# A change to a kernel

A Trainium2 kernel in raw Bass. Each change is traced through the code before it is run; then its result is given, and at the end why.

## The inputs

From the reference program:

~~~python
kernel_name = 'mk_perceiver_d2_seqx_r8_da69f1'
~~~

The reference program's inputs, by name, type and shape:

~~~text
x: float32 [2, 128, 128]
ctx_1024: float32 [2, 2048, 128]
mask_Bx1xSxS2_ff0: float32 [2, 1, 128, 2048]
L0_xattn_wq: float32 [128, 16, 8]
L0_xattn_wk: float32 [128, 16, 8]
L0_xattn_wv: float32 [128, 16, 8]
L0_xattn_wo: float32 [16, 8, 128]
L0_attn_W_dq: float32 [64, 128]
L0_attn_W_uq: float32 [128, 64]
L0_attn_W_dkv: float32 [64, 128]
L0_attn_W_uk: float32 [128, 64]
L0_attn_W_uv: float32 [128, 64]
L0_attn_W_o: float32 [128, 128]
L0_ffn_W: float32 [8, 128, 128]
L0_ffn_b: float32 [8, 128]
L0_ffn_logits: float32 [8]
L0_ffn_u: float32 [8]
L1_xattn_Wq: float32 [128, 128]
L1_xattn_Wk: float32 [128, 128]
L1_xattn_Wv: float32 [128, 128]
L1_xattn_Wo: float32 [128, 128]
L1_xattn_bo: float32 [128]
L1_attn_attn_w: float32 [384, 128]
L1_attn_attn_b: float32 [384]
L1_attn_out_w: float32 [128, 128]
L1_attn_out_b: float32 [128]
L1_ffn_router_weight: float32 [16, 128]
L1_ffn_e_bias: float32 [16]
L1_ffn_gate_w: float32 [16, 64, 128]
L1_ffn_up_w: float32 [16, 64, 128]
L1_ffn_down_w: float32 [16, 128, 64]
L1_ffn_sh_gate_w: float32 [128, 128]
L1_ffn_sh_up_w: float32 [128, 128]
L1_ffn_sh_down_w: float32 [128, 128]
~~~

## The kernel

This version passes the check below. Parts that the changes do not touch are left out, as marked.

~~~python
from contextlib import ExitStack
import numpy as np
import concourse.bass as bass
from concourse import mybir
F32 = mybir.dt.float32
BF16 = mybir.dt.bfloat16
U16 = mybir.dt.uint16
U32 = mybir.dt.uint32
I32 = mybir.dt.int32
ALU = mybir.AluOpType
ACT = mybir.ActivationFunctionType
AX = mybir.AxisListType
P = 128
B = 2
H = 16
HD = P // H
SK = 2048
NP = H // 2
NN = NP * B
KB = SK // P
PARTS = 3
SLOTS = [(0, 0), (0, 1), (0, 2), (1, 0), (1, 1), (2, 0)]
K_TIMES = [sum(kp == part for kp, _ in SLOTS) for part in range(PARTS)]
K_LOADS = 2 * PARTS
K_BASE = [sum(K_TIMES[:part]) * HD for part in range(PARTS)]
HR = len(SLOTS) * HD
HOFF = 64
VW = HD + 1
VP = 32
Q_BANK = (0, 1, 4, 5)
WARM = 36
# ... lines 32 to 39 stand in the diff
E = 16
FB = E * 64 // P
FB1 = FB + 1
GROUPS = 4
SCALE = float(HD) ** -0.5
BIG = 3.0e38
# ... lines 46 to 54 stand in the diff
PK_B1_W = 256
PK_B_W = 1454
PK_C = dict(w_dq=0, w_uqT=128, w_dkv=256)
PK_C_W = 384
PK_R = dict(u=0, logits=8, bo1=16, bv=144, bout=272, ebias=400, ones=416)
PK_R_W = 544
PK_M = dict(gate=0, up=1152, down=2304)
PK_M_W = 3456
K1_BANK = (0, 1, 2, 3)
S_BANK = ((0, 1, 2, 3), (4, 5, 6, 7))
PV_BANK = (0, 4)
# ... lines 66 to 72 stand in the diff
        sems = {}
        def S(name):
            if name not in sems:
# ... lines 76 to 82 stand in the diff
        wC = sb("wC", [64, PK_C_W])
        wR = sb("wR", [1, PK_R_W])
        wM = sb("wM", [P, PK_M_W])
# ... lines 86 to 91 stand in the diff
        kparts = sb("kparts", [P, PARTS, B * SK], BF16)
        k_rest = [sb(f"k_rest{i}", [P, 512]) for i in range(4)]
        v_all = [sb(f"v_all{l}", [P, B, KB, H, VW]) for l in range(2)]
        kpair = [sb(f"kpair{i}", [P, SK], BF16) for i in range(U)]
        q_rows = sb("q_rows", [P, NP, B * P], BF16)
        q_rest = sb("q_rest", [P, B * P])
        q_parts = sb("q_parts", [P, PARTS, B * P], BF16)
# ... lines 99 to 102 left out
        probs = sb("probs", [P, 4, 512])
# ... lines 104 to 122 left out
        s_sb = sb("s_sb", [P, 2 * 4, 512])
# ... lines 124 to 139 left out
        wk_eff = sb("wk_eff", [P, P])
        wv_eff = sb("wv_eff", [P, P])
        gum = sb("gum", [1, 64])
        gidx = sb("gidx", [1, 8], U32)
# ... lines 144 to 150 stand in the diff
        r_e = sb("r_e", [P, B, E])
        r_sc = sb("r_sc", [P, B, E])
        r_scb = sb("r_scb", [P, B, E])
        r_six = sb("r_six", [P, B * GROUPS, 6])
# ... lines 155 to 165 left out
        comb_parts = sb("comb_parts", [P, B, PARTS, E], BF16)
        combT = sb("combT", [PARTS * E, B * P], BF16)
        f_t = s_sb[:, :, :].rearrange("p w n -> p (w n)")[:, 0:FB1 * 256].rearrange("p (f t) -> p f t", t=256)
        f_h = dead_v[:, 0:FB1 * 256].rearrange("p (f t) -> p f t", t=256)
        f_c = wide[:, 0:4, :].rearrange("p w (i t) -> p (w i) t", t=256)
        def A_(k, w=P):
            return wA[:, PK_A[k]:PK_A[k] + w]
# ... lines 173 to 178 left out
        ident = A_("ident")
        ones_row = R_("ones")
        sel_o = B_("sel_o", 18)
# ... lines 182 to 187 left out
        x_out = bank[:, 6, P:2 * P]
# ... lines 189 to 206 left out
        def k_bank(l, c):
            return K1_BANK[c] if l else 4 + c
        def load_head(eng, l, p, b, u, a):
            for kp in range(PARTS):
                times = K_TIMES[kp]
                row = a * HOFF + K_BASE[kp]
# ... lines 213 to 224 stand in the diff
            sp.dma_start(wA[:, 0:PK_A1_W], packA[:, 0:PK_A1_W]).then_inc(S("in_A"), 16)
            sp.dma_start(ctxT_s[:, 0:1024], ctxT[:, 0:1024]).then_inc(S("in_ctx0"), 16)
# ... lines 227 to 237 stand in the diff
                for kp in range(PARTS):
                    sp.dma_start(kscr[l, b, kp, :, :, t:t + SK // 2],
                                 kparts[:, kp, b * SK + t:b * SK + t + SK // 2]).then_inc(S(f"k_stored{b}"), 16)
            def load_k(l, p, b, u):
                for a in range(2):
                    load_head(sp, l, p, b, u, a)
            def cross_k(l, n):
                if n % NP == (l == 0 and n < NP):
                    sp.wait_ge(S(f"k_stored{n // NP}"), 16 * 2 * PARTS * (l + 1))
                if l or n >= U:
# ... lines 248 to 259 stand in the diff
            cross_k(0, 2)
            sp.dma_start(wB[:, PK_B1_W:PK_B_W], packB[:, PK_B1_W:PK_B_W]).then_inc(S("in_B"), 16)
            for n in range(3, 6):
                cross_k(0, n)
# ... lines 264 to 266 left out
            sp.dma_start(biases[:, :, :].rearrange("p k d -> p (k d)"),
                         packR[0:1, PK_R["bo1"]:PK_R["bo1"] + 3 * P].to_broadcast([P, 3 * P])).then_inc(S("in_bias"), 16)
            for n in range(8, NN):
                cross_k(0, n)
            sp.dma_start(wM[:, :], packM).then_inc(S("in_M"), 16)
            sp.dma_start(rep[:, :].bitcast(U16), rep_d).then_inc(S("in_M"), 16)
            sp.dma_start(cm[:, :, :, :].rearrange("p t c k -> p (t c k)").bitcast(U16), cm_d).then_inc(S("in_M"), 16)
            sp.wait_ge(S("idx"), 1)
            idx = sp.value_load(gidx[0:1, 0:1], min_val=0, max_val=7)
            sp.dma_start(wsel[:, :], ffnW[bass.ds(idx, 1), :, :]).then_inc(S("in_sel"), 16)
            sp.dma_start(bsel[:, :], ffnb[bass.ds(idx, 1), :].to_broadcast([P, P])).then_inc(S("in_sel"), 16)
# ... lines 278 to 286 left out
            sp.wait_ge(S("y_ready"), 2)
            sp.dma_start(out.rearrange("b t d -> t b d"), x).then_inc(S("out_done"), 16)
            sp.wait_ge(S("out_done"), 16)
        @block.gpsimd
# ... lines 291 to 297 stand in the diff
                pool.wait_ge(S("norm_var"), norms(ph))
                pool.tensor_tensor(y0[:, r], ve[:, r], mhalf[:, r], ALU.pow).then_inc(S("norm_y0"), 1)
            def clear_v(b):
# ... lines 301 to 303 left out
                pool.memset(v32[:, b, :, HD:HD + 1], 1.0).then_inc(S("v32_ones"), 1)
            def expand_q(l, b):
                pool.wait_ge(S("q_s"), 2 * l + b + 1)
                pool.tensor_tensor(qexp[:, b, :, :], q_s[:, b, :].unsqueeze(1).to_broadcast([P, 4, P]),
                                   B_("hsel", 4).unsqueeze(2).to_broadcast([P, 4, P]), ALU.mult) \
                    .then_inc(S("qexp"), 1)
            def bias_v(b):
                pool.wait_ge(S("v32"), 2 + b + 1)
                pool.wait_ge(S("in_bias"), 16)
                v = v32[:, b, :, 0:HD]
                pool.tensor_tensor(v, v, biases[:, 1, :].rearrange("p (h d) -> p h d", h=H), ALU.add) \
                    .then_inc(S("v_biased"), 1)
            def prep_k(l, c):
                pool.wait_ge(S("k_mid"), 4 * l + c + 1)
                cols = slice(c * 512, (c + 1) * 512)
                pool.tensor_tensor(kparts[:, 2, cols], k_rest[c][:, :], kparts[:, 1, cols], ALU.subtract) \
                    .then_inc(S("k_low"), 1)
            def split_q():
                q = slice(P, 2 * P)
                pool.wait_ge(S("q_full"), 2)
                pool.tensor_tensor(q_rest[:, q], q_rest[:, q], q_parts[:, 0, q], ALU.subtract).then_inc(S("q_pool"), 1)
                pool.wait_ge(S("q_pool"), 1)
                pool.tensor_copy(q_parts[:, 1, q], q_rest[:, q]).then_inc(S("q_pool"), 1)
# ... lines 327 to 329 left out
            def split_k(l, i):
                cols = slice((4 + i) * 512, (5 + i) * 512)
                done = 3 * (4 * l + i)
                pool.wait_ge(S("k_staged"), 4 * l + i + 1)
                pool.wait_ge(S("k_low"), 8 * l + 4 + i)
                if l and i == 0:
                    pool.wait_ge(S("k_stored1"), 16 * 2 * PARTS)
                pool.tensor_copy(kparts[:, 0, cols], s_sb[:, i, :]).then_inc(S("k_pool"), 1)
# ... lines 338 to 341 left out
                pool.tensor_copy(kparts[:, 1, cols], k_rest[i][:, :]).then_inc(S("k_pool"), 1)
                pool.wait_ge(S("k_pool"), done + 3)
                pool.tensor_tensor(kparts[:, 2, cols], k_rest[i][:, :], kparts[:, 1, cols], ALU.subtract) \
                    .then_inc(S("k_low"), 1)
            def cross(l):
                g0 = NN * l
                for i in range(4 - K_LATE[l]):
                    split_k(l, i)
                for n in range(NN):
# ... lines 351 to 355 left out
                    pool.tensor_copy(m3[:, :, HR], negm[n % 2][:, :]).then_inc(S("m_high"), 1)
# ... lines 357 to 372 left out
            pool.tensor_copy(ident_b[:, :], ident).then_inc(S("idents"), 1)
            for c in range(4):
                prep_k(0, c)
            pool.wait_ge(S("m_zero"), 2)
# ... lines 377 to 392 left out
                pool.wait_ge(S("f_inner"), f + 1)
                pool.wait_ge(S("f_weight"), 1)
                pool.tensor_tensor(f_h[:, f, :], f_h[:, f, :], f_c[:, f, :], ALU.mult).then_inc(S("f_scaled"), 1)
# ... lines 396 to 401 stand in the diff
                ins.then_inc(S("act_link"), 1)
                act.wait_ge(S("act_link"), chain[0])
            def copy(dst, src, scale=1.0):
                return act.activation(dst, src, ACT.Copy, scale=scale)
            def prep_k(l, c):
                act.wait_ge(S("k_proj"), 4 * l + c + 1)
                if l and c == 0:
                    act.wait_ge(S("k_stored0"), 16 * 2 * PARTS)
                copy(kparts[:, 0, c * 512:(c + 1) * 512], bank[:, k_bank(l, c), :]).then_inc(S("k_high"), 1)
            def stage_k(l, i):
                act.wait_ge(S("k_ramp"), 4 * l + i + 1)
                copy(s_sb[:, i, :], bank[:, EARLY_BANK[l][i], :]).then_inc(S("k_staged"), 1)
            def prep_v(l, c):
                act.wait_ge(S("v_proj"), 8 * l + c + 1)
                copy(v_all[l][:, c // 4, c % 4 * 4:c % 4 * 4 + 4, :, 0:HD],
                     bank[:, V_BANK[l][c], :].rearrange("p (k h d) -> p k h d", k=4, h=H)).then_inc(S("v_copied"), 1)
            def norm(ph, src=bank[:, 0, 0:256]):
                act.wait_ge(S("norm_xnTp"), turns(ph))
                r = span(ph)
                copy(xnT[:, r.start * P:r.stop * P], src, -0.5).then_inc(S("norm_xnT"), 1)
# ... lines 422 to 433 left out
            def query(l):
                act.wait_ge(S("q_proj"), l + 1)
                copy(q_parts[:, 0, :], bank[:, 1, 0:256], SCALE).then_inc(S("q_high"), 1)
# ... lines 437 to 440 left out
            def cross(l):
                g0 = NN * l
                def put_qe(n):
                    act.wait_ge(S("qe_rows"), g0 + n + 1)
                    copy(q_exp[n % 2][:, :], bank[:, 6, 0:P]).then_inc(S("qe_put"), 1)
                def take_o(n):
                    act.wait_ge(S("pv_done"), 4 * (g0 + n + 1))
                    copy(o_sb[n % 2][:, :], bank[:, 7, 0:P]).then_inc(S("o_taken"), 1)
                def exp_unit(n, j):
                    act.wait_ge(S("b_done"), 8 * (g0 + n) + j + 1)
                    if j % 2 == 0 and 4 * (g0 + n) + j // 2 >= 2:
                        act.wait_ge(S("pv_done"), 4 * (g0 + n) + j // 2 - 1)
                    act.activation(probs[:, j % 4, :], bank[:, 4 + j % 2, :], ACT.Exp).then_inc(S("exp_done"), 1)
                def take_x(n):
                    act.wait_ge(S("x_made"), x_before(l, n) + 1)
                    if n == 9:
                        copy(oT[:, 0:P], x_out).then_inc(S("x_taken"), 1)
                    elif n == 12:
                        copy(xnT[:, 0:P], x_out, -0.5).then_inc(S("x_taken"), 1)
                    elif n == 13:
                        half_q(l, 0, x_out).then_inc(S("q_s"), 1)
                    elif n == 14:
                        half_k(l, 0, x_out).then_inc(S("k_s"), 1)
                    else:
                        half_v(l, 0, x_out).then_inc(S("v32"), 1)
                def fold(step):
                    act.wait_ge(S("fold_p"), step)
                    if step == 1:
                        copy(v_eff[:, :], bank[0:64, 7, P:2 * P])
                        copy(w_gT[:, :], bank[:, 7, 2 * P:3 * P])
                        copy(w_g[:, :], bank[:, 7, 3 * P:4 * P]).then_inc(S("fold_c"), 1)
                    elif step == 2:
                        copy(k_effT[:, :], bank[0:64, 6, P:2 * P])
                        copy(wv_eff[:, :], bank[:, 6, 2 * P:3 * P]).then_inc(S("fold_c"), 1)
                    else:
# ... lines 476 to 491 stand in the diff
                for n in range(NN):
                    for j in range(8):
                        exp_unit(n, j)
# ... lines 495 to 498 left out
                        if l and j == 3 and n < NP:
                            act.wait_ge(S("q_piece"), n + 1)
                            copy(q_rows[:, n, P:2 * P], x_out).then_inc(S("q_pieced"), 1)
# ... lines 502 to 508 left out
            def self_attention(l):
                def exp_fill(b):
                    act.wait_ge(S("s_neg"), 2 * l + b + 1)
                    act.activation(e_fill[:, b, :].rearrange("p (g j) -> p g j", g=4),
                                   s_max_of(b), ACT.Exp,
                                   bias=B_("fill", 1)).then_inc(S("e_fill"), 1)
                def exp_group(b, g):
                    act.wait_ge(S("st_done"), 8 * l + 4 * b + g + 1)
                    act.activation(s_sb[:, 4 * b + g, :], bank[:, S_BANK[b][g], :], ACT.Exp).then_inc(S("s_exp"), 1)
                def flat(b):
                    act.wait_ge(S("pv_self"), 8 * l + 4 * b + 4)
                    copy(o_flat[:, b, :], bank[:, PV_BANK[b], :]).then_inc(S("o_flat2"), 1)
                act.wait_ge(S("oT_p"), l + 1)
                copy(oT[:, P:2 * P], bank[:, 4, 0:P]).then_inc(S("oT"), 1)
# ... lines 523 to 531 left out
                copy(s_row[:, 0, :, :].rearrange("p j q -> p (j q)"), bank[:, S_BANK[0][3], :]).then_inc(S("s_row"), 1)
# ... lines 533 to 541 left out
                if l == 0:
                    prep_v(1, 1)
                if l:
                    for b in range(B):
                        act.wait_ge(S("attT_p"), b + 1)
                        copy(attT[:, b * P:(b + 1) * P], bank[:, (3, 6)[b], 0:P]).then_inc(S("attT"), 1)
            act.wait_ge(S("in_R"), 16)
            link(act.activation(gum[:, 0:8], R_("u", 8), ACT.Ln))
# ... lines 550 to 573 stand in the diff
            norm("n2a", bank[:, 0, 0:P])
            stage_k(1, 1)
            prep_v(1, 2)
            norm("n2b", bank[:, 0, P:2 * P])
            prep_v(1, 3)
            norm("n3a", bank[:, 0, 0:P])
            act.wait_ge(S("q_proj"), 2)
            copy(q_parts[:, 0, 0:P], bank[:, 1, 0:P], SCALE).then_inc(S("q_high"), 1)
            stage_k(1, 2)
            act.wait_ge(S("q_placed"), 2)
            copy(q_rows[:, 0:4, 0:P].rearrange("p (g i) q -> p g i q", g=2),
                 bank[:, 0:2, 0:2 * P].rearrange("p g (i q) -> p g i q", i=2)).then_inc(S("q_rows"), 1)
            norm("n3b", bank[:, 6, 0:P])
            stage_k(1, 3)
# ... lines 588 to 591 left out
            act.activation(r_e[:, :, :], bank[:, 1, 0:2 * E].rearrange("p (b e) -> p b e", b=B),
                           ACT.Exp, scale=-1.0).then_inc(S("r_exp"), 1)
# ... lines 594 to 599 left out
            copy(combT[:, :], bank[0:PARTS * E, 3, 0:256]).then_inc(S("combT"), 1)
            silu(8)
            act.wait_ge(S("rep_done"), 1)
            copy(f_c[:, 0:2, :], bank[:, r_bank(0), :].rearrange("p (i t) -> p i t", i=2)).then_inc(S("f_weight"), 1)
        @block.vector
        def _(dve):
# ... lines 606 to 611 left out
            for i in range(2):
                V.memset(m_rows[i][:, :], 0.0).then_inc(S("m_zero"), 1)
                V.memset(v_all[i][:, :, :, :, HD:VW], 1.0).then_inc(S("v_zero"), 1)
# ... lines 615 to 622 left out
            def variance(ph):
                r = span(ph)
                V.tensor_scalar(ve[:, r], mv[:, r, 1], EPS, None, ALU.add).then_inc(S("norm_var"), 1)
# ... lines 626 to 647 left out
            def add_out(l, b, src):
                link(V.tensor_tensor(x[:, b, :], src, x[:, b, :], ALU.add))
            def expand_k(l, b):
                dve.wait_ge(S("k_s"), 2 * l + b + 1)
                V.tensor_tensor(kexp[:, b, :, :], k_s[:, b, :].unsqueeze(1).to_broadcast([P, 4, P]),
                                B_("hsel", 4).unsqueeze(2).to_broadcast([P, 4, P]), ALU.mult).then_inc(S("kexp"), 1)
            def divide(l, b):
                dve.wait_ge(S("o_heads"), NN * l + NP * (b + 1))
                V.reciprocal(o_rec[:, b, :], heads_ps(b)[:, :, HD]).then_inc(S("o_rec"), 1)
                dve.wait_ge(S("o_rec"), B * l + b + 1)
                V.tensor_tensor(onorm[:, b, :].rearrange("p (h d) -> p h d", h=H), heads_ps(b)[:, :, 0:HD],
                                o_rec[:, b, :].unsqueeze(2).to_broadcast([P, H, HD]), ALU.mult) \
                    .then_inc(S("o_div"), 1)
            def prep_k(l, c):
                k = 4 * l + c
                cols = slice(c * 512, (c + 1) * 512)
# ... lines 664 to 671 stand in the diff
                link(V.scalar_tensor_tensor(q_rest[:, q], bank[:, 1, q], SCALE, q_parts[:, 0, q],
                                            ALU.mult, ALU.subtract))
                link(V.tensor_copy(q_parts[:, 1, q], q_rest[:, q]))
                V.tensor_tensor(q_parts[:, 2, q], q_rest[:, q], q_parts[:, 1, q], ALU.subtract) \
                    .then_inc(S("q_split"), 1)
            def choose():
                dve.wait_ge(S("gum_lse"), 1)
                link(V.tensor_scalar(gum[:, 36:44], gum[:, 16:24], gum[:, 33:34], None, ALU.subtract))
                dve.wait_ge(S("gum_ln"), 1)
                link(V.tensor_tensor(gum[:, 44:52], gum[:, 36:44], gum[:, 8:16], ALU.subtract))
                link(V.max(gum[:, 52:60], gum[:, 44:52]))
                V.max_index(gidx[:, :], gum[:, 52:60], gum[:, 44:52]).then_inc(S("idx"), 1)
            def put_rows(l, k):
                dve.wait_ge(S("q_placed"), l + 1)
                V.tensor_copy(q_rows[:, 2 * k:2 * k + 2, :],
                              bank[:, Q_BANK[k], :].rearrange("p (i q) -> p i q", i=2)).then_inc(S("q_rows2"), 1)
            def cross(l):
                g0 = NN * l
                def maxima(n, w):
                    dve.wait_ge(S("a_done"), 4 * (g0 + n) + w + 1)
                    V.tensor_reduce(mx[n % 2][:, w, :], bank[:, 2 * (w % 2):2 * (w % 2) + 2, :], AX.X, ALU.max) \
                        .then_inc(S("max_done"), 1)
                def negate(n):
                    dve.wait_ge(S("max_done"), 4 * (g0 + n + 1))
                    if g0 + n >= 2:
                        dve.wait_ge(S("m_rows"), g0 + n - 1)
                    V.tensor_reduce(negm[n % 2][:, :], mx[n % 2][:, :, :].rearrange("p w a -> p a w"), AX.X, ALU.max,
                                    negate=True).then_inc(S("neg_done"), 1)
                if l:
                    dve.wait_ge(S("q_placed"), 2)
                    V.tensor_copy(q_rows[:, 4:8, 0:P].rearrange("p (g i) q -> p g i q", g=2),
                                  bank[:, 4:6, 0:2 * P].rearrange("p g (i q) -> p g i q", i=2)).then_inc(S("q_rows2"), 1)
# ... lines 704 to 708 left out
                for n in range(NN):
# ... lines 710 to 719 left out
                    if l and n == 4:
                        add_bias(biases[:, 0, :], lambda: dve.wait_ge(S("in_bias"), 16))
                        V.tensor_scalar(bq_s[:, :], B_("bq", 1), SCALE, None, ALU.mult).then_inc(S("bq_s"), 1)
                    if n == 8:
                        divide(l, 0)
                    elif n == 10:
                        dve.wait_ge(S("x_made"), x_before(l, n) + 1)
                        V.tensor_tensor(x[:, 0, :], x_out, x[:, 0, :], ALU.add).then_inc(S("x_taken"), 1)
# ... lines 728 to 740 left out
            def self_attention(l, within=None):
# ... lines 742 to 802 left out
                else:
                    for b in range(B):
                        dve.wait_ge(S("att_out"), b + 1)
                        link(V.tensor_tensor(x[:, b, :], bank[:, PV_BANK[b], 0:P], x[:, b, :], ALU.add))
                        stats(b)
            dve.wait_ge(S("in_R"), 16)
            link(V.tensor_reduce(gum[:, 34:35], R_("logits", 8), AX.X, ALU.max))
            V.tensor_scalar(gum[:, 16:24], R_("logits", 8), gum[:, 34:35], None, ALU.subtract) \
                .then_inc(S("gum_shift"), 1)
            def gum_sum():
                dve.wait_ge(S("gum_exp"), 1)
                V.tensor_reduce(gum[:, 32:33], gum[:, 24:32], AX.X, ALU.add).then_inc(S("gum_sum"), 1)
            dve.wait_ge(S("in_A"), 16)
            norm("n0", gum_sum)
            for c in range(4):
                prep_k(0, c)
            query(0)
# ... lines 820 to 829 stand in the diff
            def add_bias(bias, ready):
                ready()
                link(V.tensor_tensor(x[:, :, :], x[:, :, :], bias.unsqueeze(1).to_broadcast([P, B, P]), ALU.add))
            self_attention(0)
            def add_choice(ph, b):
                dve.wait_ge(S("norm_xn"), rows_of(ph, b))
                link(V.tensor_tensor(x[:, b, :], x[:, b, :], bsel[:, :], ALU.add))
            def add_ff(b):
                dve.wait_ge(S("ff_out"), b + 1)
                link(V.tensor_tensor(x[:, b, :], bank[:, (1, 4)[b], 0:P], x[:, b, :], ALU.add))
# ... lines 840 to 858 left out
            V.tensor_tensor(r_scb[:, :, :], r_sc[:, :, :],
                            bank[:, 1, 64:64 + E].unsqueeze(1).to_broadcast([P, B, E]), ALU.add).then_inc(S("r_biased"), 1)
# ... lines 861 to 906 left out
            for b in range(B):
                dve.wait_ge(S("down_done"), 1)
                V.tensor_tensor(x[:, b, :], bank[:, b, 0:P], x[:, b, :], ALU.add).then_inc(S("y_ready"), 1)
        @block.tensor
        def _(pe):
            T = nc.tensor
            def mm(out_, lhsT, rhs, start=True, stop=True, **kw):
                return T.matmul(out_, lhsT=lhsT, rhs=rhs, start=start, stop=stop, **kw)
            def keep_clock(o, n):
                for _ in range(n):
                    mm(bank[:, o, :], ident_b[:, :], selq[:, 0:512])
            def prep_k(l, c):
# ... lines 919 to 929 stand in the diff
            def v_tile(out_, l, t):
                return mm(out_, ctxT_s[:, t * P:(t + 1) * P], WV[l])
            def prep_v(l, c):
                used = [i for i in range(c) if V_BANK[l][i] == V_BANK[l][c]]
                if used:
                    pe.wait_ge(S("v_copied"), 8 * l + used[-1] + 1)
                for i in range(4):
                    last = v_tile(bank[:, V_BANK[l][c], i * P:(i + 1) * P], l, 4 * c + i)
                last.then_inc(S("v_proj"), 1)
            def transpose_xn(ph):
                keep_clock(*KEEP_NORM[ph])
                for b in range(B):
                    pe.wait_ge(S("norm_xn"), rows_of(ph, b))
                    last = T.transpose(bank[:, 0, b * P:(b + 1) * P], xn[:, b, :], ident)
# ... lines 944 to 949 left out
            def mask(b, t, groups):
# ... lines 951 to 957 left out
            def query():
                mm(bank[:, 1, 0:256], WQ[0], xnT[:, :]).then_inc(S("q_proj"), 1)
            def half_query(b, o, c=0):
                pe.wait_ge(S("norm_xnT"), turns(("n3a", "n3b")[b]))
                mm(bank[:, o, c:c + P], WQ[1], xnT[:, b * P:(b + 1) * P]).then_inc(S("q_proj"), 1)
            def half_turn(ph, out_):
                b = HALVES[ph][0]
                pe.wait_ge(S("norm_xn"), rows_of(ph, b))
                T.transpose(out_, xn[:, b, :], ident).then_inc(S("norm_xnTp"), 1)
# ... lines 967 to 995 left out
            def cross(l, masked):
                g0 = NN * l
# ... lines 998 to 1022 left out
                def fold(step):
                    if step == 1:
                        pe.wait_ge(S("in_C"), 32)
                        pe.wait_ge(S("v_copied"), 7)
# ... lines 1027 to 1033 left out
                    else:
                        pe.wait_ge(S("fold_c"), 2)
                        last = mm(x_out, C_("w_dkv"), k_effT[:, :])
                    last.then_inc(S("fold_p"), 1)
                def put_exp(n):
                    pe.wait_ge(S("m_rows"), g0 + n + 1)
                    if g0 + n:
                        pe.wait_ge(S("qe_put"), g0 + n)
# ... lines 1042 to 1046 left out
                        wait_x(n)
                    if l and 1 <= n <= NP:
                        pe.wait_ge(S("q_pieced"), n)
                    mm(bank[:, 6, 0:P], m_rows[n % 2][:, :], ident_b[:, :], stop=False)
# ... lines 1051 to 1058 stand in the diff
                    rows, keys = slice(a * HOFF, (a + 1) * HOFF), slice(w * 512, (w + 1) * 512)
                    o = bank[:, 2 * (w % 2) + a, :]
                    last = mm(o, q_rows[rows, n % NP, (n // NP) * P:(n // NP + 1) * P], kpair[n % U][rows, keys],
                              stop=not masked)
                    if masked:
                        last = mm(o, ident, mask_s[:, n // NP, keys], start=False)
                    return last
                def b_unit(n, j):
                    k, a = j // 2, j % 2
                    rows = slice(a * HOFF, (a + 1) * HOFF)
                    if j == 0:
                        pe.wait_ge(S("qe_put"), g0 + n + 1)
                    if n == 0 and j < 2:
                        pe.wait_ge(S("v_copied"), 8 * (l + 1))
                    if 8 * (g0 + n) + j >= 2:
                        pe.wait_ge(S("exp_done"), 8 * (g0 + n) + j - 1)
# ... lines 1075 to 1081 left out
                def pv_group(n, k):
                    if k == 0 and g0 + n:
                        pe.wait_ge(S("o_taken"), g0 + n)
                    if k == 0 and g0 + n == 0:
                        pe.wait_ge(S("fold_c"), 1)
                    pe.wait_ge(S("exp_done"), 8 * (g0 + n) + 2 * k + 2)
                    for t in range(4):
                        for a in range(2):
                            row = (2 * a + t % 2) * 32
                            last = mm(bank[row:row + VW, 7, 0:P], v_all[l][:, n // NP, 4 * k + t, n % NP * 2 + a, :],
                                      probs[:, 2 * (k % 2) + a, t * P:(t + 1) * P],
                                      start=(k == 0 and t < 2), stop=(k == KB // 4 - 1 and t >= 2))
                    last.then_inc(S("pv_done"), 1)
                def heads(n):
                    if g0 + n == 0:
                        pe.wait_ge(S("in_B"), 16)
                    pe.wait_ge(S("o_taken"), g0 + n + 1)
                    mm(heads_ps(n // NP)[:, n % NP * 2:n % NP * 2 + 2, :], o_sb[n % 2][:, :], sel_o) \
# ... lines 1100 to 1108 stand in the diff
                    a_ready(n, w)
                    a_head(n, w, 0)
                    a_head(n, w, 1).then_inc(S("a_done"), 1)
# ... lines 1112 to 1120 stand in the diff
                if l == 0:
                    fold(1)
                for n in range(NN):
                    for k in range(4):
# ... lines 1125 to 1151 left out
                pe.wait_ge(S("max_done"), g0 * 4 + 4 * NN)
                if l == 0:
                    pe.wait_ge(S("k_rest1"), 4 + 4)
# ... lines 1155 to 1157 left out
            def self_attention(l):
# ... lines 1159 to 1173 left out
                def later(b, groups):
# ... lines 1175 to 1204 left out
                T.transpose(bank[:, 4, 0:P], onorm[:, 1, :], ident).then_inc(S("oT_p"), 1)
# ... lines 1206 to 1215 left out
                T.transpose(bank[:, 4, P:2 * P], xn[:, 1, :], ident).then_inc(S("norm_xnTp"), 1)
# ... lines 1217 to 1225 left out
                if l == 0:
                    pe.wait_ge(S("v_copied"), 8 + 1)
# ... lines 1228 to 1253 left out
                if l == 0:
                    prep_v(1, 1)
                else:
                    keep_clock(7, 4)
                    for b in range(B):
                        pe.wait_ge(S("att"), 3 + b)
                        T.transpose(bank[:, (3, 6)[b], 0:P], att[:, b, :], ident).then_inc(S("attT_p"), 1)
# ... lines 1261 to 1263 left out
            pe.wait_ge(S("m_zero"), 2)
# ... lines 1265 to 1267 left out
            for c in range(3):
                prep_k(0, c)
            transpose_xn("n0")
            prep_k(0, 3)
# ... lines 1272 to 1294 stand in the diff
                cross(0, True)
            with pe.Else():
                cross(0, False)
            self_attention(0)
            pe.wait_ge(S("att"), 2)
            early_k(1, 0)
            pe.wait_ge(S("v_copied"), 8 + 2)
            early_k(1, 1)
# ... lines 1303 to 1306 left out
            for c in range(2, 4):
                prep_v(1, c)
# ... lines 1309 to 1361 left out
            for b in range(B):
                last = mm(bank[0:PARTS * E, 3, b * P:(b + 1) * P], comb_parts[:, b, :, :].rearrange("p s e -> p (s e)"),
# ... lines 1364 to 1373 left out
def constants():
    one = np.uint16(0x3F80)
    selq = np.zeros((P, 2, PARTS, P), np.uint16)
    for h in range(H):
# ... lines 1378 to 1383 stand in the diff
            sel_o[t * 32 + c, t // 2, c] = 1.0
    hsel = np.zeros((P, 4), np.float32)
    qsel = np.zeros((P, 4), np.float32)
    for h in range(H):
        hsel[h * HD:(h + 1) * HD, h % 4] = 1.0
        qsel[h * HD:(h + 1) * HD, h // 4] = SCALE
    rep = np.zeros((PARTS, E, FB * P), np.uint16)
    for e in range(E):
        rep[:, e, e * 64:(e + 1) * 64] = one
    rep = rep.reshape(PARTS * E, FB * P)
    fill = np.full((P, 1), -10000.0, np.float32)
    fill[P - 1] = -BIG
    later = np.arange(P)[:, None] < np.arange(P)[None, :]
# ... lines 1397 to 1412 stand in the diff
    bq, bk, bv = (ab[:, i].reshape(P) for i in range(3))
    packB = np.concatenate([f["L0_attn_W_o"].T, f["L0_attn_W_uv"], f["L0_attn_W_uk"], f["L1_xattn_Wk"].T,
                            f["L1_xattn_Wv"].T, f["L1_xattn_Wq"].T, f["L1_xattn_Wo"].T, aq, ak, av,
                            f["L1_attn_out_w"].T, f["L1_ffn_router_weight"].T, hsel, qsel, sel_o,
                            bq[:, None], bk[:, None], fill, -fill, upper], axis=1)
    packC = np.concatenate([f["L0_attn_W_dq"], f["L0_attn_W_uq"].T, f["L0_attn_W_dkv"]], axis=1)
    packR = np.concatenate([f["L0_ffn_u"], f["L0_ffn_logits"], f["L1_xattn_bo"], bv, f["L1_attn_out_b"],
                            f["L1_ffn_e_bias"], np.ones(P, np.float32)])[None, :]
    down = np.concatenate([f["L1_ffn_down_w"].transpose(0, 2, 1).reshape(E * 64, P), f["L1_ffn_sh_down_w"].T], axis=0)
    packM = np.concatenate([f["L1_ffn_gate_w"].reshape(E * 64, P).T, f["L1_ffn_sh_gate_w"].T,
                            f["L1_ffn_up_w"].reshape(E * 64, P).T, f["L1_ffn_sh_up_w"].T,
# ... lines 1424 to 1430 stand in the diff
        a = np.ascontiguousarray(a)
        arrays["in_" + name] = a
        args.append(nc.dram_tensor("in_" + name, a.shape, mybir.dt.from_np(a.dtype), kind="ExternalInput").ap())
    out = nc.dram_tensor("out_0", (B, P, P), F32, kind="ExternalOutput").ap()
    perceiver_kernel(nc, *args, out)
    r = run_bass_kernel_spmd(nc, [arrays], core_ids=[0])
    return r.results[0]["out_0"]
~~~

## The check

Each version is built for the chip and then run in the instruction-level simulator with its race detector on. The run must end, and the outputs must be finite and agree with the reference within bounds. A version can fail by a data race, a semaphore race, a deadlock, NaN or inf, wrong values, a read of memory that it has not written, or a refusal by the build. The simulator fills memory that was never written with NaN and refuses most reads of bytes that still belong to an earlier tile.

## Change 1, to the kernel above

~~~diff
--- before.py
+++ after.py
@@ -32,8 +32,8 @@
 NORMS = ("n0", "n1a", "n1b", "n2a", "n2b", "n3a", "n3b", "n4a", "n4b", "n5")
 HALVES = dict(n1a=(0,), n1b=(1,), n2a=(0,), n2b=(1,), n3a=(0,), n3b=(1,), n4a=(0,), n4b=(1,))
 KEEP_NORM = dict(n0=(7, 0), n5=(7, 15))
-EARLY_BANK = ((2, 3, 6, 7), (2, 3, 2, 7))
-V_BANK = ((2, 3, 6, 2, 4, 5, 7, 4), (7, 3, 7, 6, 4, 5, 4, 5))
+EARLY_BANK = ((6, 7, 6, 7), (2, 3, 2, 7))
+V_BANK = ((2, 3, 6, 7, 4, 5, 4, 5), (7, 3, 7, 6, 4, 5, 4, 5))
 V_EARLY = (4, 4)
 K_LATE = (1, 4)
 U = 4
@@ -46,9 +46,9 @@
 BIGHALF = 2.0e38
 EPS = 1e-5
 ROUTED_SCALE = 2.5
-PK_A = dict(x=0, wk0=256, ident=384, wq0=512, wv0=640, wo0=768)
+PK_A = dict(x=0, wk0=256, ident=384, wq0=512, wv0=640, wo0=768, kone=896)
 PK_A1_W = 512
-PK_A_W = 896
+PK_A_W = 897
 PK_B = dict(w_oT=0, w_uv=128, w_uk=192, wk1=256, wv1=384, wq1=512, wo1=640, aq=768, ak=896, av=1024,
             aoT=1152, router=1280, hsel=1296, qsel=1300, sel_o=1304, bq=1322, bk=1323,
             fill=1324, nfill=1325, upper=1326)
@@ -66,7 +66,7 @@
 BACK_BANK = (1, 5)
 SUF_BANK = 2
 X_UNIT = (9, 10, 12, 13, 14, 15)
-def perceiver_kernel(nc, packA, packB, packC, packR, packM, ffnW, ffnb, mask, ctxT, selq_d, rep_d, cm_d, out):
+def perceiver_kernel(nc, packA, packB, packC, packR, packM, ffnW, ffnb, mask, ctxT, selq_d, selk_d, rep_d, cm_d, out):
     with ExitStack() as ctx:
         def sb(name, shape, dt=F32):
             return ctx.enter_context(nc.sbuf_tensor(name, shape, dt))
@@ -76,7 +76,6 @@
                 sems[name] = ctx.enter_context(nc.semaphore(name))
             return sems[name]
         bank = ctx.enter_context(nc.psum_tensor("bank", [P, 8, 512], F32))
-        kfirst = nc.dram_tensor("k_first_rows", (2 * HD, PARTS, SK), BF16, kind="Internal").ap()
         kscr = nc.dram_tensor("k_scratch", (2, B, PARTS, H, HD, SK), BF16, kind="Internal").ap()
         wA = sb("wA", [P, PK_A_W])
         wB = sb("wB", [P, PK_B_W])
@@ -86,6 +85,7 @@
         ctxT_s = sb("ctxT_s", [P, B * SK])
         mask_s = sb("mask_s", [P, B, SK])
         selq = sb("selq", [P, 2 * PARTS * P], BF16)
+        selk = sb("selk", [4 * HD, PARTS * P], BF16)
         rep = sb("rep", [PARTS * E, FB * P], BF16)
         ident_b = sb("ident_b", [P, P], BF16)
         cm = sb("cm", [P, 2, 4, P], BF16)
@@ -144,7 +144,7 @@
         wsel = sb("wsel", [P, P])
         bsel = sb("bsel", [P, P])
         biases = sb("biases", [P, 3, P])
-        flag_f = sb("flag_f", [P, 3])
+        flag_f = sb("flag_f", [P, 4])
         flag_i = sb("flag_i", [1, 1], I32)
         ones_sq = sb("ones_sq", [P, P])
         ones_col = ones_sq[:, 0:1]
@@ -213,12 +213,6 @@
                 src = kscr[l, b, kp, p * 2 + a:p * 2 + a + 1, :, :].rearrange("h d t -> (h d) t")
                 src = src.unsqueeze(1).to_broadcast([HD, times, SK])
                 eng.dma_start(kpair[u][row:row + times * HD, :], src).then_inc(S(f"k_loaded{u}"), 16)
-        def first_head(eng, a):
-            for kp in range(PARTS):
-                times = K_TIMES[kp]
-                row = a * HOFF + K_BASE[kp]
-                src = kfirst[a * HD:(a + 1) * HD, kp, :].unsqueeze(1).to_broadcast([HD, times, SK])
-                eng.dma_start(kpair[0][row:row + times * HD, :], src).then_inc(S("k_loaded0"), 16)
         block = ctx.enter_context(nc.Block())
         @block.sync
         def _(sp):
@@ -227,11 +221,11 @@
             sp.dma_start(wA[:, PK_A1_W:PK_A_W], packA[:, PK_A1_W:PK_A_W]).then_inc(S("in_A2"), 16)
             sp.dma_start(ctxT_s[:, 1024:2048], ctxT[:, 1024:2048]).then_inc(S("in_ctx1"), 16)
             sp.dma_start(selq[:, :].bitcast(U16), selq_d).then_inc(S("in_selq"), 16)
+            for b in range(B):
+                sp.dma_start(mask_s[:, b, :], mask[b, 0, :, :]).then_inc(S(f"in_mask{b}"), 16)
             for c in range(2, 4):
                 sp.dma_start(ctxT_s[:, c * 1024:(c + 1) * 1024], ctxT[:, c * 1024:(c + 1) * 1024]) \
                     .then_inc(S(f"in_ctx{c}"), 16)
-            for b in range(B):
-                sp.dma_start(mask_s[:, b, :], mask[b, 0, :, :]).then_inc(S(f"in_mask{b}"), 16)
             def store_k(l, b, half):
                 sp.wait_ge(S("k_low"), 8 * l + 4 * b + 2 * half + 2)
                 t = half * SK // 2
@@ -248,12 +242,8 @@
                     sp.wait_ge(S("b_done"), 8 * (NN * l + n - U + 1))
                 load_k(l, n % NP, n // NP, n % U)
             store_k(0, 0, 0)
-            sp.wait_ge(S("k_low"), 4)
-            sp.dma_start(kfirst, kparts[0:2 * HD, :, 0:SK]).then_inc(S("k_first"), 16)
             store_k(0, 0, 1)
-            sp.wait_ge(S("k_first"), 16)
-            sp.wait_ge(S("k_ones"), U)
-            first_head(sp, 0)
+            sp.wait_ge(S("k_ones"), U - 1)
             cross_k(0, 1)
             sp.dma_start(wB[:, 0:PK_B1_W], packB[:, 0:PK_B1_W]).then_inc(S("in_C"), 16)
             sp.dma_start(wC[:, :], packC).then_inc(S("in_C"), 16)
@@ -291,7 +281,7 @@
         def _(pool):
             pool.memset(mhalf[:, :], -0.5).then_inc(S("mhalf"), 1)
             two_ones = float(np.array([0x3F80, 0x3F80], np.uint16).view(np.float32)[0])
-            for i in range(U):
+            for i in range(1, U):
                 pool.memset(kpair[i][:, :].bitcast(F32), two_ones).then_inc(S("k_ones"), 1)
             def norm(ph):
                 r = span(ph)
@@ -396,6 +386,7 @@
         @block.scalar
         def _(act):
             act.dma_start(wR[:, :], packR).then_inc(S("in_R"), 16)
+            act.dma_start(selk[:, :].bitcast(U16), selk_d).then_inc(S("in_selk"), 16)
             chain = [0]
             def link(ins):
                 chain[0] += 1
@@ -476,16 +467,15 @@
                         copy(wk_eff[:, :], x_out).then_inc(S("fold_c"), 1)
                 k1_after = {(14, 7): 0, (15, 2): 1, (15, 4): 2, (15, 6): 3}
                 if l == 0:
-                    act.wait_ge(S("gum_sum"), 1)
-                    act.activation(gum[:, 33:34], gum[:, 32:33], ACT.Ln).then_inc(S("gum_lse"), 1)
-                    act.wait_ge(S("gum_lse"), 1)
-                    act.activation(gum[:, 62:63], gum[:, 33:34], ACT.Exp, scale=-1.0)
-                for c in range(V_EARLY[l], 8):
-                    if l and c == 4:
-                        act.wait_ge(S("q_proj"), 3)
-                        copy(q_parts[:, 0, P:2 * P], x_out, SCALE).then_inc(S("q_full"), 1)
-                        copy(q_rest[:, P:2 * P], x_out, SCALE).then_inc(S("q_full"), 1)
-                    prep_v(l, c)
+                    for i in range(4):
+                        stage_k(0, i)
+                        prep_v(0, 4 + i)
+                else:
+                    act.wait_ge(S("q_proj"), 3)
+                    copy(q_parts[:, 0, P:2 * P], x_out, SCALE).then_inc(S("q_full"), 1)
+                    copy(q_rest[:, P:2 * P], x_out, SCALE).then_inc(S("q_full"), 1)
+                    for c in range(4, 8):
+                        prep_v(l, c)
                 put_qe(0)
                 if l == 0:
                     fold(1)
@@ -550,24 +540,38 @@
             act.activation(gum[:, 8:16], gum[:, 0:8], ACT.Ln, scale=-1.0).then_inc(S("gum_ln"), 1)
             act.wait_ge(S("gum_shift"), 1)
             act.activation(gum[:, 24:32], gum[:, 16:24], ACT.Exp).then_inc(S("gum_exp"), 1)
+            act.wait_ge(S("gum_sum"), 1)
+            act.activation(gum[:, 33:34], gum[:, 32:33], ACT.Ln).then_inc(S("gum_lse"), 1)
+            act.wait_ge(S("gum_lse"), 1)
+            act.activation(gum[:, 62:63], gum[:, 33:34], ACT.Exp, scale=-1.0)
             for c in range(3):
                 prep_k(0, c)
             norm("n0")
             prep_k(0, 3)
             query(0)
-            for i in range(4):
-                stage_k(0, i)
+            def mid_k(c):
+                act.wait_ge(S("k_rest1"), c + 1)
+                copy(kparts[:, 1, c * 512:(c + 1) * 512], k_rest[c][:, :]).then_inc(S("k_mid"), 1)
+            def first_rows(c):
+                act.wait_ge(S("k_sel"), c + 1)
+                act.activation(kpair[0][:, c * 512:(c + 1) * 512], bank[:, k_bank(0, c), :], ACT.Identity,
+                               bias=A_("kone", 1)).then_inc(S("k_first"), 1)
+            mid_k(2)
+            mid_k(3)
+            act.wait_ge(S("in_A2"), 16)
+            first_rows(0)
             prep_v(0, 0)
+            first_rows(1)
+            prep_v(0, 1)
+            first_rows(2)
+            first_rows(3)
             act.wait_ge(S("in_mask1"), 16)
-            act.activation(probs[:, :, :].rearrange("p w n -> p (w n)"), mask_s[:, 1, :], ACT.Abs,
+            act.activation(probs[:, 0:2, :].rearrange("p w n -> p (w n)"), mask_s[:, 1, SK // 2:SK], ACT.Abs,
                            accum_out=flag_f[:, 1:2]).then_inc(S("mask1_sum"), 1)
-            act.wait_ge(S("k_ones"), U)
-            act.wait_ge(S("k_first"), 16)
-            first_head(act, 1)
             for k in range(2):
                 put_rows(0, k)
-            for c in range(1, V_EARLY[0]):
-                prep_v(0, c)
+            prep_v(0, 2)
+            prep_v(0, 3)
             cross(0)
             self_attention(0)
             stage_k(1, 0)
@@ -664,8 +668,9 @@
                 dve.wait_ge(S("k_high"), k + 1)
                 V.tensor_tensor(k_rest[c][:, :], bank[:, k_bank(l, c), :], kparts[:, 0, cols], ALU.subtract) \
                     .then_inc(S("k_rest1"), 1)
-                dve.wait_ge(S("k_rest1"), k + 1)
-                V.tensor_copy(kparts[:, 1, cols], k_rest[c][:, :]).then_inc(S("k_mid"), 1)
+                if l or c < 2:
+                    dve.wait_ge(S("k_rest1"), k + 1)
+                    V.tensor_copy(kparts[:, 1, cols], k_rest[c][:, :]).then_inc(S("k_mid"), 1)
             def query(l):
                 q = slice(0, P if l else 2 * P)
                 dve.wait_ge(S("q_high"), l + 1)
@@ -820,10 +825,13 @@
             dve.wait_ge(S("in_mask0"), 16)
             V.tensor_scalar(s_sb[:, 4:8, :].rearrange("p w n -> p (w n)"), mask_s[:, 0, :], 0.0, None, ALU.not_equal,
                             ALU.add, accum_out=flag_f[:, 0:1])
+            dve.wait_ge(S("in_mask1"), 16)
+            V.tensor_scalar(s_sb[:, 6:8, :].rearrange("p w n -> p (w n)"), mask_s[:, 1, 0:SK // 2], 0.0, None,
+                            ALU.not_equal, ALU.add, accum_out=flag_f[:, 3:4])
             dve.wait_ge(S("mask1_sum"), 1)
             V.tensor_scalar(flag_f[:, 2:3], flag_f[:, 1:2], 0.0, None, ALU.not_equal).then_inc(S("flag_rows"), 1)
             dve.wait_ge(S("flag_sum"), 1)
-            V.tensor_copy(flag_i[:, :], bank[0:1, 7, 0:1]).then_inc(S("flag"), 1)
+            V.tensor_copy(flag_i[:, :], bank[0:1, 2, 0:1]).then_inc(S("flag"), 1)
             for k in range(2, 4):
                 put_rows(0, k)
             cross(0)
@@ -919,11 +927,17 @@
                 if l == 0:
                     pe.wait_ge(S(f"in_ctx{c // 2}"), 16)
                 mm(bank[:, k_bank(l, c), :], WK[l], ctxT_s[:, c * 512:(c + 1) * 512]).then_inc(S("k_proj"), 1)
+            def first_k(c):
+                pe.wait_ge(S("k_low"), c + 1)
+                for s in range(PARTS):
+                    last = mm(bank[:, k_bank(0, c), :], selk[:, s * P:(s + 1) * P],
+                              kparts[0:4 * HD, s, c * 512:(c + 1) * 512], start=(s == 0), stop=(s == PARTS - 1))
+                last.then_inc(S("k_sel"), 1)
             def early_k(l, i):
                 if l == 0:
                     pe.wait_ge(S(f"in_ctx{2 + i // 2}"), 16)
                     if i >= 2:
-                        pe.wait_ge(S("k_rest1"), i + 1)
+                        pe.wait_ge(S("k_staged"), i - 1)
                 elif i >= 2:
                     pe.wait_ge(S("k_staged"), 4 + i - 1)
                 mm(bank[:, EARLY_BANK[l][i], :], WK[l], ctxT_s[:, (4 + i) * 512:(5 + i) * 512]).then_inc(S("k_ramp"), 1)
@@ -1051,8 +1065,10 @@
                     mm(bank[:, 6, 0:P], ident_b[:, :], q_rows[:, n % NP, (n // NP) * P:(n // NP + 1) * P], start=False) \
                         .then_inc(S("qe_rows"), 1)
                 def a_ready(n, w):
-                    if w == 0:
-                        pe.wait_ge(S(f"k_loaded{n % U}"), K_LOADS * 16 * ((g0 + n) // U + 1))
+                    if g0 + n == 0:
+                        pe.wait_ge(S("k_first"), w + 1)
+                    elif w == 0:
+                        pe.wait_ge(S(f"k_loaded{n % U}"), K_LOADS * 16 * ((g0 + n) // U + (n % U > 0)))
                     if 4 * (g0 + n) + w >= 2:
                         pe.wait_ge(S("max_done"), 4 * (g0 + n) + w - 1)
                 def a_head(n, w, a):
@@ -1100,9 +1116,6 @@
                         .then_inc(S("o_heads"), 1)
                 k1_at = {(14, 3): 0, (15, 0): 1, (15, 1): 2, (15, 2): 3}
                 pe.wait_ge(S("q_rows"), 2 + l)
-                if l == 0:
-                    pe.wait_ge(S("q_rows2"), 2)
-                    pe.wait_ge(S("v_copied"), V_EARLY[0])
                 for i, (n, w) in enumerate([(0, 0), (0, 1), (0, 2), (0, 3), (1, 0), (1, 1)]):
                     if l and i == 1:
                         pe.wait_ge(S("k_staged"), 7)
@@ -1112,9 +1125,27 @@
                     if l and i == 1:
                         half_query(1, 6, P)
                         pe.wait_ge(S("q_rows2"), 3)
-                    if 1 <= i < 5:
+                    if l and 1 <= i < 5:
                         prep_v(l, V_EARLY[l] + i - 1)
-                if l:
+                    if l == 0 and i == 0:
+                        pe.wait_ge(S("v_copied"), 4)
+                        early_k(0, 0)
+                    elif l == 0 and i == 1:
+                        pe.wait_ge(S("q_rows2"), 2)
+                        prep_v(0, 4)
+                    elif l == 0 and i == 2:
+                        early_k(0, 1)
+                    elif l == 0 and i == 3:
+                        prep_v(0, 5)
+                        early_k(0, 2)
+                    elif l == 0 and i == 4:
+                        prep_v(0, 6)
+                        early_k(0, 3)
+                    elif l == 0 and i == 5:
+                        prep_v(0, 7)
+                if l == 0:
+                    pe.wait_ge(S("k_staged"), 4)
+                else:
                     pe.wait_ge(S("q_full"), 2)
                     pe.wait_ge(S("k_staged"), 8)
                 put_exp(0)
@@ -1272,23 +1303,26 @@
             pe.wait_ge(S("norm_xnT"), turns("n0"))
             pe.wait_ge(S("in_A2"), 16)
             query()
-            for i in range(4):
-                early_k(0, i)
-            for c in range(2):
-                pe.wait_ge(S("k_staged"), c + 1)
-                prep_v(0, c)
+            pe.wait_ge(S("in_selk"), 16)
+            first_k(0)
+            prep_v(0, 0)
+            first_k(1)
+            prep_v(0, 1)
+            first_k(2)
+            first_k(3)
             pe.wait_ge(S("q_split"), 1)
-            pe.wait_ge(S("k_rest1"), 4)
             pe.wait_ge(S("in_selq"), 16)
+            pe.wait_ge(S("k_first"), 2)
+            pe.wait_ge(S("idents"), 1)
             place_q()
-            pe.wait_ge(S("k_staged"), 4)
+            pe.wait_ge(S("k_first"), 4)
             prep_v(0, 2)
+            prep_v(0, 3)
             pe.wait_ge(S("flag_rows"), 1)
-            mm(bank[0:1, 7, 0:1], flag_f[:, 0:1], ones_col, stop=False)
-            mm(bank[0:1, 7, 0:1], flag_f[:, 2:3], ones_col, start=False).then_inc(S("flag_sum"), 1)
-            pe.wait_ge(S("m_zero"), 2)
-            pe.wait_ge(S("idents"), 1)
-            prep_v(0, 3)
+            pe.wait_ge(S("v_copied"), 1)
+            mm(bank[0:1, 2, 0:1], flag_f[:, 0:1], ones_col, stop=False)
+            mm(bank[0:1, 2, 0:1], flag_f[:, 3:4], ones_col, start=False, stop=False)
+            mm(bank[0:1, 2, 0:1], flag_f[:, 2:3], ones_col, start=False).then_inc(S("flag_sum"), 1)
             pe.wait_ge(S("flag"), 1)
             entries = pe.value_load(flag_i[0:1, 0:1], min_val=0, max_val=P * B * SK)
             with pe.If(entries > 0):
@@ -1378,6 +1412,12 @@
         for kp, qp in SLOTS:
             for d in range(HD):
                 selq[h * HD + d, h // 2 % 2, qp, (h % 2) * HOFF + K_BASE[kp] + d * K_TIMES[kp] + qp] = one
+    selk = np.zeros((4 * HD, PARTS, P), np.uint16)
+    for h in range(2):
+        for kp, qp in SLOTS:
+            for d in range(HD):
+                selk[h * HD + d, kp, h * HOFF + K_BASE[kp] + d * K_TIMES[kp] + qp] = one
+    kone = np.array([[float(r % HOFF >= HR)] for r in range(P)], np.float32)
     sel_o = np.zeros((P, 2, 9), np.float32)
     for t in range(4):
         for c in range(VW):
@@ -1397,16 +1437,16 @@
     low = np.uint16(np.float32(-BIG).view(np.uint32) >> 16)
     cm = np.stack([np.where(m, low, np.uint16(0)).reshape(4, 32, P).transpose(1, 0, 2) for m in (later, later.T)], axis=1)
     cm = np.tile(cm.reshape(32, 8 * P), (4, 1)).astype(np.uint16)
-    return cm, fill, later.T.astype(np.float32), selq.reshape(P, 2 * PARTS * P), sel_o.reshape(P, 18), hsel, qsel, rep
+    return cm, fill, later.T.astype(np.float32), selq.reshape(P, 2 * PARTS * P), selk.reshape(4 * HD, PARTS * P), kone, sel_o.reshape(P, 18), hsel, qsel, rep
 def kernel(**inp):
     import concourse.bacc as bacc
     from concourse.bass_utils import run_bass_kernel_spmd
     f = {k: np.ascontiguousarray(v) for k, v in inp.items()}
-    cm, fill, upper, selq, sel_o, hsel, qsel, rep = constants()
+    cm, fill, upper, selq, selk, kone, sel_o, hsel, qsel, rep = constants()
     x = f["x"]
     ident = np.eye(P, dtype=np.float32)
     packA = np.concatenate([x[0], x[1], f["L0_xattn_wk"].reshape(P, P), ident, f["L0_xattn_wq"].reshape(P, P),
-                            f["L0_xattn_wv"].reshape(P, P), f["L0_xattn_wo"].reshape(P, P)], axis=1)
+                            f["L0_xattn_wv"].reshape(P, P), f["L0_xattn_wo"].reshape(P, P), kone], axis=1)
     aw = f["L1_attn_attn_w"].reshape(H, 3, HD, P)
     ab = f["L1_attn_attn_b"].reshape(H, 3, HD)
     aq, ak, av = (aw[:, i].reshape(P, P).T for i in range(3))
@@ -1424,7 +1464,7 @@
                             down.reshape(FB1, P, P).transpose(1, 0, 2).reshape(P, FB1 * P)], axis=1)
     ctxT = f["ctx_1024"].reshape(B * SK, P).T
     ins = dict(packA=packA, packB=packB, packC=packC, packR=packR, packM=packM, ffnW=f["L0_ffn_W"], ffnb=f["L0_ffn_b"],
-               mask=f["mask_Bx1xSxS2_ff0"], ctxT=ctxT, selq_d=selq, rep_d=rep, cm_d=cm)
+               mask=f["mask_Bx1xSxS2_ff0"], ctxT=ctxT, selq_d=selq, selk_d=selk, rep_d=rep, cm_d=cm)
     nc = bacc.Bacc("TRN2", target_bir_lowering=False, num_devices=1)
     arrays, args = {}, []
     for name, a in ins.items():
~~~

### Trace

1. Hunks in order.
- `EARLY_BANK[0]` becomes (6,7,6,7) and `V_BANK[0]` becomes (2,3,6,7,4,5,4,5).
- `wA` grows to 897 columns with `kone`.
- New input `selk_d`, SBUF `selk` [32, 384] bf16 (HD=8), and `flag_f` with 4 columns; DRAM `kfirst` and `first_head` go.
- SP: masks load before ctx2/3; waits `k_ones` 3.
- Pool: memset only of kpair[1..3].
- ACT: `selk` DMA, gum work moved earlier, `mid_k(2/3)`, `first_rows` into kpair[0], half of mask 1, `stage_k(0,i)` moved into cross.
- DVE: `k_mid` only for c<2 in layer 0; other half of mask 1; flag read in bank 2.
- PE: `first_k`, new waits for early_k and kpair[0], flag matmuls in bank 2, interleaved ramp in cross.
- Host: `selk`, `kone`, argument lists.

2. Does `selk` reproduce the DMA layout? K_TIMES=[3,2,1], K_BASE=[0,24,40], HR=48. The DMA put head a, element d, copy j at a*64+K_BASE[kp]+d*times+j. `selk[h * HD + d, kp, h * HOFF + K_BASE[kp] + d * K_TIMES[kp] + qp] = one` gives the same row, since qp is 0..times-1. Each output row has one source across the three matmuls, so its fp32 sum is that bf16 value plus zeros, and the bf16 write is exact. Rows 48-63 and 112-127 sum to 0 and take the bias 1 from `kone`, replacing the removed memset. The later n=4 load touches only rows 0-47 and 64-111, so the ones stay.

3. Are the new operands legal and loaded? lhsT is [32,128] and rhs `kparts[0:32, s, 512 cols]`, both bf16; the output is one 2 KiB bank. `kone` is [128,1] at column 896, inside `packA[:, PK_A1_W:PK_A_W]`, and ACT waits `in_A2` 16 before `first_rows(0)`. PE waits `in_selk` 16. ScalarE may read PSUM and write bf16 to SBUF. The `ins` dict order matches the signature, and `constants` returns in the order unpacked. SBUF growth is 768 + 4 + 4 bytes plus padding, which is small.

4. Two engines now increment `k_mid`. Can ACT's increment meet pool's wait for 2? `mid_k(2)` waits `k_rest1` 3. DVE issues mid(0), mid(1), then rest(2), and VectorE is strict FIFO per the Trainium skill's PSUM page, so `k_rest1`=3 comes after two `k_mid` increments. ACT then supplies 3 and 4 in order. DVE's fifth increment, in layer 1, waits `k_high` 5, which ACT issues after `mid_k(3)`. Every count has one meaning.

5. PE `first_k(c)` overwrites bank 4+c. Its wait `k_low` c+1 follows pool's read of kparts mid, which follows `k_rest1`, which follows DVE's read of that bank; ACT's own read precedes `k_high`. All three kparts of chunk c are written by then. Layer 1 rewrites kparts only after ACT has passed `k_sel` 4. No read is left open.

6. Bank reuse after that. place_q writes Q_BANK (0,1,4,5): banks 4 and 5 are held by `k_first` 2, bank 1 by `q_split` 1, bank 0 by the earlier `norm_xnT` wait. prep_v(0,2) and (0,3) write banks 6 and 7 after `k_first` 4. prep_v(0,0) and (0,1) write 2 and 3, which no printed early reader holds. The flag matmuls use bank 2 after `v_copied` 1; DVE reads it and PE waits `flag` before cross writes bank 2.

7. Startup cycle? ACT now waits `gum_sum` before prep_k(0,*). DVE's `gum_sum` needs `gum_exp`, already issued by ACT, and runs as the callback of norm("n0"); that norm's body is left out, but the ACT part of n0 is its final turn to xnT, with PE in between. ACT then: mid 2, mid 3, first 0, v0, first 1, v1, first 2, first 3, mask, put_rows, v2, v3. PE: first 0, v0, first 1, v1, first 2, first 3, place_q, v2, v3. The orders agree. Pool needs `k_mid` 3 and 4, which come before ACT's first `k_sel` wait.

8. Mask flag. DVE counts mask 0 into column 0 and elements 0..1023 of mask 1 into column 3; ACT sums Abs over 1024..2047 into column 1, turned into column 2. Columns 0, 3 and 2 are summed with start only on the first. `flag_rows` is on the last of the DVE's in-order writes. s_sb[:,6:8] is 1024 elements, matching; the two dummy writes overlap on one FIFO engine and nobody reads them. probs[:,0:2] is also 1024. Both halves are covered.

9. Cross ramp, layer 0.
- i=0: A(0,0) into banks 0,1 after `q_rows` 2; then `v_copied` 4 frees banks 2,3,6,7; early 0 into bank 6.
- i=1: A(0,1) into 2,3; `q_rows2` 2 frees 4,5; prep_v 4 into bank 4.
- i=2: A(0,2) waits `max_done` 1; early 1 into bank 7.
- i=3: A(0,3); prep_v 5 into bank 5; early 2 into bank 6 waits `k_staged` 1.
- i=4: A(1,0) waits `k_loaded1`; prep_v 6 waits `v_copied` 5; early 3 waits `k_staged` 2.
- i=5: prep_v 7 waits `v_copied` 6.
ACT alternates stage 0, v4, stage 1, v5, stage 2, v6, stage 3, v7, each produced in that order. Context: early 0 waits `in_ctx2` before prep_v 4 and 5; early 2 waits `in_ctx3` before prep_v 6.

10. Could DVE wait for `k_staged` 4 before its first maxima? PE's A(0,2) needs `max_done` 1 before early 1, so that would be a cycle. The late split (K_LATE[0]=1) is Pool's; it is in left-out lines and cannot be placed. The printed lines show no such wait on DVE. Pool's first three splits need only stages 0..2 and precede its row work, while PE's put_exp(0) comes after `k_staged` 4; no cycle there.

11. Later users: b_unit n=0 waits `v_copied` 8 for banks 4,5; put_exp's bank 6 and fold's bank 7 come after `k_staged` 4. Layer 1's ACT and PE branches unroll to the same sequence as before.

12. kpair counts. For n=0 PE waits `k_first` w+1. n=1: 96*(0+1). n=4: 96*(1+0), the first load into kpair[0]. n=5: 96*2. Layer 1, n=0: 96*4, for loads 4, 8, 12, 16. SP waits `b_done` 8 before the n=4 load, so ACT's writes and PE's reads are done. cross_k(0,1) waits `k_stored0` 96 = two stores of three DMAs, and `k_ones` 3 matches three memsets.

13. No fault is found. The riskiest new access is ACT's write of kpair[0] from banks that PE rewrites; it is closed by `pe.wait_ge(S("k_low"), c + 1)` and `pe.wait_ge(S("k_first"), w + 1)`. What remains is the unprinted place of the late split. The forecast is a pass.

Verdict before the run: it passes the check (chance of passing: 83 in 100).

### Result

The version failed with a data race.

~~~text
RaceCondition: Single-core race (core 0)
WRITE(s_sb) without proper synchronization with prior op WRITE(s_sb) which is DVE instruction #31, but this WRITE is only synchronized with DVE instructions through #29.
Prior Instruction I-1732 : DVE TensorScalarPtr wait:S[in_mask0]>=16 out=[dt.float32@s_sb_set+2048:[[4096, 128], [1, 2048]], dt.float32@flag_f_set:[[4, 128], [1, 1]]] in=[dt.float32@mask_s_set:[[4096, 128], [1, 2048]], 0] op0=AluOpType.not_equal reverse0=False op1=AluOpType.add reverse1=False apply_transpose=False is_tensor_scalar_addr=False is_scalar_tensor_tensor=False is_tensor_tensor_scan=False negate_second_output=False 
Current Instruction I-1734 : DVE TensorScalarPtr wait:S[in_mask1]>=16 out=[dt.float32@s_sb_set+3072:[[4096, 128], [1, 1024]], dt.float32@flag_f_set+3:[[4, 128], [1, 1]]] in=[dt.float32@mask_s_set+2048:[[4096, 128], [1, 1024]], 0] op0=AluOpType.not_equal reverse0=False op1=AluOpType.add reverse1=False apply_transpose=False is_tensor_scalar_addr=False is_scalar_tensor_tensor=False is_tensor_tensor_scan=False negate_second_output=False 
~~~

## Trying a fix

The message names two DVE writes of `s_sb`. I-1732, DVE instruction #31, waits `in_mask0` and writes 2048 elements from offset 2048, that is `s_sb[:, 4:8, :]`. I-1734 waits `in_mask1` and writes 1024 from offset 3072, `s_sb[:, 6:8, :]`, so all its elements lie in the first range. It is ordered only through #29. The added mask 1 count set this off: its only wait is for a DMA, and the mask 0 count raises no semaphore. Step 8 saw the overlap and excused it by the FIFO, but issue order is not completion. The repair can make the second write wait for the first. `link` on the mask 0 count does that; moving the scratch to `s_sb[:, 0:4, :]` would meet the bytes of `stage_k`. The `flag_f` columns are disjoint.

~~~diff
--- before.py
+++ after.py
@@ -824,6 +824,6 @@
             query(0)
             dve.wait_ge(S("in_mask0"), 16)
-            V.tensor_scalar(s_sb[:, 4:8, :].rearrange("p w n -> p (w n)"), mask_s[:, 0, :], 0.0, None, ALU.not_equal,
-                            ALU.add, accum_out=flag_f[:, 0:1])
+            link(V.tensor_scalar(s_sb[:, 4:8, :].rearrange("p w n -> p (w n)"), mask_s[:, 0, :], 0.0, None, ALU.not_equal,
+                                 ALU.add, accum_out=flag_f[:, 0:1]))
             dve.wait_ge(S("in_mask1"), 16)
             V.tensor_scalar(s_sb[:, 6:8, :].rearrange("p w n -> p (w n)"), mask_s[:, 1, 0:SK // 2], 0.0, None,
~~~

With `link`, the mask 0 count should raise the DVE chain semaphore and the engine should wait for it before the mask 1 count starts, so the overlapping writes are ordered. The DVE form of `link` is left out, but its printed uses are likely the same as on ACT. The wait depends only on an earlier DVE instruction, so it adds no cycle. The remaining risk is a hidden second fault, chiefly the unprinted late split of step 10. Chance of passing: 84 in 100.

The patched version passed the check.

The run confirms that ordering the two counts is enough; the patched version was not run on a chip. The patch removes the reported race, because the second count now waits for the first to complete. By the printed lines, a scratch disjoint from both other dumps, such as `probs[:, 2:4, :]`, would need no wait between the two counts; left-out lines may use those bytes. The DVE body of `link` is left out, and the forecast said that it guessed at it.

## Why change 1 failed

The message gives the deciding rule: two overlapping writes on DVE need a completion wait between them, queue order not being accepted. Before the change the mask 0 count was the only printed mask count on DVE to dump into `s_sb`. Mask 1 was summed whole on ACT, with its dump in `probs`, so the pair did not exist.

On a chip the bytes have no use: both outputs are dumps, and the wanted counts go to separate columns, `flag_f[:, 0:1]` and `flag_f[:, 3:4]`. Whichever dump write lands last, the flag is the same, so by the printed code only the checker objects (not run on a chip).

The trace in hindsight. Step 8 went wrong. It closed the overlap with "the two dummy writes overlap on one FIFO engine and nobody reads them". In-order issue was taken for a wait until the first write had completed, and the harmlessness of the values for acceptance by the race detector, which compares accesses and not uses. The Trainium skill's VectorE page says that the DRAIN is not a data-visibility fence and does not make a same-engine read-after-write safe; for this pair of writes the rule rests on the message. The printed code pointed the same way: `V.reciprocal(...)` is followed by `dve.wait_ge(S("o_rec"), B * l + b + 1)`. In the failing version the first count has neither `link` nor `then_inc`.

Step 8 also rested `flag_rows` on "the DVE's in-order writes", a different assumption, that the completion increment of a later DVE instruction covers the earlier ones: PE reads columns 0 and 3 after an increment carried only by the later column-2 instruction. For column 3 the patched version keeps that arrangement, and the check accepts it. Step 4 used FIFO in the same way, with `k_rest1` from the instruction issued after the two `k_mid` increments, and the check passed it. Step 13's "No fault is found" falls with step 8. The late split that steps 10 and 13 left open raised no fault in the run of the patched version.

To carry over. When a change adds a DVE instruction whose output, throwaway or not, goes into a buffer that an earlier DVE instruction writes, intersect the two element ranges and look for a wait that covers the first write's completion, even if nobody reads the bytes. The message shows this for DVE; the three flag matmuls, which accumulate into one element on TensorE with no wait between them, pass the check.
